# A change to a kernel

A Trainium2 kernel in raw Bass. Each change is traced through the code before it is run; then its result is given, and at the end why.

## The inputs

From the reference program:

~~~python
kernel_name = 'mk_gnn_preln_d4_gnn_r32_426ea2'
~~~

The reference program's inputs, by name, type and shape:

~~~text
x: float32 [3125, 128]
src: int32 [50000]
dst: int32 [50000]
edge_attr_64: float32 [50000, 64]
L0_gnn_W: float32 [128, 128]
L0_gnn_b: float32 [128]
L0_gnn_gamma: float32 [128]
L0_gnn_beta: float32 [128]
L1_gnn_Wq: float32 [128, 128]
L1_gnn_bq: float32 [128]
L1_gnn_Wk: float32 [128, 128]
L1_gnn_bk: float32 [128]
L1_gnn_Wv: float32 [128, 128]
L1_gnn_bv: float32 [128]
L1_gnn_We: float32 [64, 128]
L1_gnn_Wskip: float32 [128, 128]
L1_gnn_bskip: float32 [128]
L1_gnn_g1: float32 [128]
L1_gnn_b1: float32 [128]
L1_gnn_g2: float32 [128]
L1_gnn_b2: float32 [128]
L1_gnn_Wf1: float32 [128, 512]
L1_gnn_bf1: float32 [512]
L1_gnn_Wf2: float32 [512, 128]
L1_gnn_bf2: float32 [128]
L2_gnn_fc1_w: float32 [384, 128]
L2_gnn_attn_l1: float32 [3, 128]
L2_gnn_attn_r1: float32 [3, 128]
L2_gnn_res1_w: float32 [384, 128]
L2_gnn_bias1: float32 [3, 128]
L2_gnn_fc2_w: float32 [128, 384]
L2_gnn_attn_l2: float32 [1, 128]
L2_gnn_attn_r2: float32 [1, 128]
L2_gnn_res2_w: float32 [128, 384]
L2_gnn_bias2: float32 [1, 128]
L3_gnn_Wl0: float32 [128, 128]
L3_gnn_Wr0: float32 [128, 128]
L3_gnn_b0: float32 [128]
L3_gnn_g0: float32 [128]
L3_gnn_be0: float32 [128]
L3_gnn_rm0: float32 [128]
L3_gnn_rv0: float32 [128]
L3_gnn_Wl1: float32 [128, 128]
L3_gnn_Wr1: float32 [128, 128]
L3_gnn_b1: float32 [128]
L3_gnn_g1: float32 [128]
L3_gnn_be1: float32 [128]
L3_gnn_rm1: float32 [128]
L3_gnn_rv1: float32 [128]
~~~

## The kernel

This version passes the check below. Parts that the changes do not touch are left out, as marked.

~~~python
from contextlib import ExitStack
import concourse.bass as bass
import numpy as np
from concourse import mybir
F32 = mybir.dt.float32
BF16 = mybir.dt.bfloat16
I32 = mybir.dt.int32
ALU = mybir.AluOpType
ACT = mybir.ActivationFunctionType
AX_X = mybir.AxisListType.X
P = 128
N, E, D, ED = 3125, 50000, 128, 64
# ... lines 13 to 18 left out
GC = 4
NG = -(-E // (P * GC))
CH = NG * GC
EP = CH * P
QA = 4
CQ = CH // QA
# ... lines 25 to 29 left out
BANK = 512
UNROLL = 4
WEIGHTED = {"attn": (H1, C1, 0.25), "gat1": (H2, D, 1.0), "gat2": (1, D, 1.0)}
PASSES = tuple(WEIGHTED)
DG = 4
# ... lines 35 to 74 left out
assert NG % 2 == 0 and CH % QA == 0 and CQ <= P
# ... lines 76 to 79 left out
        self.sem = sem
# ... lines 81 to 83 left out
class RingSignal:
# ... lines 85 to 91 left out
    def of(self, r):
        return self.sems[r % self.ring]
    def at(self, p, g, before=0):
# ... lines 95 to 111 left out
        self.sem, self.n, self.place, self.seq = sem, 0, {}, {}
# ... lines 113 to 127 left out
def gnn_stack_kernel(nc, out, x, src, dst, edge_attr_64, **w):
    ctx = ExitStack()
    with ctx:
        def sb(name, shape, dt=F32):
            return ctx.enter_context(nc.sbuf_tensor(name, shape, dt))
        def sem(name):
            return ctx.enter_context(nc.semaphore(name))
        def hbm(name, shape, dt=F32):
            return nc.dram_tensor(name, shape, dt, kind="Internal").ap()
        esrc = hbm("esrc", [EP], I32)
        edst = hbm("edst", [P + EP], I32)
# ... lines 139 to 144 stand in the diff
                   "gat2": hbm("t_gat2", [NP, D + 1])}
        adj_hbm = hbm("adj_hbm", [NC, P, KEYS * P], BF16)
        starts = {"attn": hbm("starts_q", [EP + NP, D]), "gat1": hbm("starts_er1", [EP + NP, H2]),
                  "gat2": hbm("starts_er2", [EP + NP, 2])}
        er_tab = {"gat1": hbm("er_gat1", [NP, H2]), "gat2": hbm("er_gat2", [NP, 2])}
        ends = {p: hbm(f"ends_{p}", [EP + P + CH, width(p)]) for p in PASSES}
        ident = sb("ident", [P, P])
        ones = sb("ones", [P, P])
        upper = sb("upper", [P, P])
        iota_row = sb("iota_row", [P, P])
# ... lines 155 to 161 stand in the diff
        span_m = sb("span_m", [H1, 4, CH])
        spread = sb("spread", [H1, P])
        deg = sb("deg", [P, 2, NT])
# ... lines 165 to 171 left out
        ntmp_i = sb("ntmp_i", [P, 5, NT], I32)
        end_i = sb("end_i", [P, NT], I32)
        zrow = sb("zrow", [P, 392])
        pad_i = sb("pad_i", [P, 4], I32)
# ... lines 176 to 207 left out
        falls = sb("falls", [CQ, 1])
        unsorted_i = sb("unsorted_i", [1, 1], I32)
        rec = sb("rec", [P, 2, NT * H1])
        step_i = sb("step_i", [P, 3, NC], I32)
# ... lines 212 to 224 left out
        arena = sb("arena", [P, 29476])
# ... lines 226 to 233 left out
        q_b = place(9700, P, UNROLL, GC, D)
# ... lines 235 to 238 left out
        at_b = place(25132, P, UNROLL, GC, ED)
        at_t = place(26156, ED, 2, GC * P)
        brk_b = place(27180, PB * H1, UNROLL, P + 1)
# ... lines 242 to 257 left out
        first_rows = place(23384, CQ, QA, D)
        er_r = place(23896, CQ, QA, P * H2)
        goes_on = place(25432, CQ, QA, P)
        r_rows = place(9700, CQ, QA, wide_w)
        z_rows = place(11748, CQ, QA, wide_w)
        f_rows = place(13296, CQ, QA, wide_w)
# ... lines 264 to 277 left out
        work_at = vrow_at + NC * DG * D
        adj = carve(arena, {"adj": (P, (2, KEYS, P), BF16)})["adj"]
        adj_end = adj[:, (NC - 1) % 2, :, :].rearrange("p k s -> p (k s)")[:, 0:KEYS * LAST]
        early_steps = carve(arena, {"es": (P, (NC, P), I32), "ed": (P, (NC, P), I32), "key_i": (P, (NC, P), I32),
                                    "lo_s": (P, (NC, P), F32)}, vrow_at)
        es, ed, key_i, lo_s = (early_steps[k] for k in ("es", "ed", "key_i", "lo_s"))
        look = carve(arena, {"cmp": (P, (NC, CH - 1), F32), "val_i": (P, (CH,), I32), "val_f": (P, (CH,), F32),
                             }, 8000)
# ... lines 286 to 295 stand in the diff
        agg_t = carve(arena, {"agg_t": (P, (NP,), F32)})["agg_t"]
        ring_at = 25 * (D + 1) + 7
        ring = carve(arena, {"ring": (P, (RING, HI * DG * P), BF16)}, ring_at)["ring"]
# ... lines 299 to 304 left out
        sels = carve(arena, {"sel": (P, (SEL_W,), F32), "sel_b": (P, (SPAN_AT[NC],), BF16)}, work_at)
        sel_early, sel_b = sels["sel"], sels["sel_b"]
        by_dl = place(3200, DG, NGRP, DG)
        sel_of = {"gcn": sel_early, "sage1": sel_late, "sage2": sel_late}
        xs_of = {"gcn": xs0, "sage1": xs1, "sage2": xs1}
# ... lines 310 to 318 stand in the diff
        z_b = sb("z_b", [P, GC, H2])
        logit = sb("logit", [P, 2, PB * H1])
        dif = sb("dif", [P, 2, PB * H1])
        by_block = carve(h_sb[:, :, :].rearrange("p t c -> p (t c)"), {
            "src_k": (P, (CH,), I32), "dst_k": (P, (CH,), I32), "dst_kf": (P, (CH,), F32), "rank": (P, (CH,), F32),
            "rank_i": (P, (3, CH), I32), "pay": (P, (5, GC), I32), "attr_k": (P, (GC, ED), F32)})
# ... lines 325 to 328 left out
        ps = ctx.enter_context(nc.psum_tensor("ps", [P, 8 * BANK], F32))
        def bank(b, n=1):
            return ps[:, b * BANK:(b + n) * BANK]
# ... lines 332 to 337 left out
        LOADED = 16 * (20 + 3 + 10 + 3)
        s_small, s_src, s_ones = sem("s_small"), sem("s_src"), sem("s_ones")
        key_late = sem("key_late")
# ... lines 341 to 346 stand in the diff
        attr_in = RingSignal([sem(f"attr_in{i}") for i in range(4)], ("attn",))
        brk_in = RingSignal([sem(f"brk_in{i}") for i in range(4)], wp, n=NPR)
        same_in = RingSignal([sem(f"same_in{i}") for i in range(4)], wp)
        same_out = RingSignal([sem(f"same_out{i}") for i in range(4)], ("gcn",))
        dst_row_in = RingSignal([sem(f"dst_row_in{i}") for i in range(4)], ("gcn",))
# ... lines 352 to 362 left out
        built = sem("built")
        adj_done = sem("adj_done")
# ... lines 365 to 396 left out
        col_ps, col_ex, col_done, col_back, col_out = (sem(f"col_{k}") for k in ("ps", "ex", "done", "back", "out"))
# ... lines 398 to 438 left out
        chain("prep", ["consts", "pads", "iota_f", "look_lt", "look_sum", "look_ps", "look_i",
# ... lines 440 to 451 left out
        bnd_c, s_bnd = own_chain("s_bnd", ["ps", "sb", "link", "cont"])
        wt_c, s_wts = own_chain("s_wts", ["ps", "sb"])
        bn_c, s_bn = own_chain("s_bn", ["var", "sd", "rs", "a", "b1", "b2", "b3"])
        in_c, s_in = own_chain("s_in", ["ps", "by_dl", "tiny", "read", "cum_ps", "tot", "cum", "max", "scan", "ex", "last"])
# ... lines 456 to 464 left out
        def bc(ap, shape):
            return ap.to_broadcast(shape)
# ... lines 467 to 473 left out
            return xs0[:, TURNS[j][0]:TURNS[j][1], s * D:(s + 1) * D]
        def split_at(order, b):
            return [(step, j) for step, j in order.seq["n0"]
# ... lines 477 to 482 stand in the diff
            return v_late[:, ch % 2, 0:(DG if ch < NC - 1 else 1), :]
        SUM_BANKS = (4, 6, 1)
        TURN_BANK = {"attn": 2, "gat1": 3, "gat2": 3}
        def sum_bank(i):
            return SUM_BANKS[i % 3 if i < 2 * NG - 2 else i - (2 * NG - 2)]
        def sum_banks(i):
            return bank(sum_bank(i), 2).rearrange("p (b c) -> p b c", c=BANK)
# ... lines 490 to 509 left out
        firsts = {p: (i + 1) * 16 * QA for i, p in enumerate(PASSES)}
# ... lines 511 to 514 left out
        def _(sp):
# ... lines 516 to 527 left out
            edges(dst_r[:, 0:3, :], by_row(dst[0:3 * CQ * P], 3))
            edges(prev_r[:, 1:3, :], by_row(dst[CQ * P - 1:3 * CQ * P - 1], 2))
            edges(prev_r[1:CQ, 0, :], row_of_blocks(dst[P - 1:CQ * P - 1]))
# ... lines 531 to 534 left out
            listed(edst[P:P + E].rearrange("(a n) -> a n", a=16), dst.rearrange("(a n) -> a n", a=16))
            listed(esrc[0:E].rearrange("(a n) -> a n", a=16), src.rearrange("(a n) -> a n", a=16))
            sp.wait_ge(s_setup, 2)
            listed(edst[0:P].rearrange("(p a) -> p a", a=1), pad_i[:, 0:1])
            npad = EP - E
            for d_ap, o in ((esrc, 0), (edst, P)):
                listed(d_ap[o + E:o + E + P].rearrange("(p a) -> p a", a=1), pad_i[:, 1:2])
                listed(d_ap[o + E + P:o + EP].rearrange("(p a) -> p a", a=1), pad_i[0:npad - P, 1:2])
# ... lines 543 to 546 left out
            fill(eattr[EP - P:EP, :], zrow[:, 0:ED])
# ... lines 548 to 552 left out
            weights = [(t[:, :], w[k].rearrange("(a n) -> a n", a=1).to_broadcast([P, D]))
                       for k, t in rows.items() if k != "L2_gnn_bias2"]
            weights += [(b_qkv[:, i * D:(i + 1) * D], w[f"L1_gnn_{k}"].rearrange("(a n) -> a n", a=1).to_broadcast([P, D]))
                        for i, k in enumerate(("bq", "bk", "bv"))]
            weights += [(rows["L2_gnn_bias2"][:, :], w["L2_gnn_bias2"].to_broadcast([P, D])), (w0[:, :], w["L0_gnn_W"])]
# ... lines 558 to 562 left out
            weights += [(ends[p][EP:EP + P, :], zrow[:, 0:width(p)]) for p in PASSES]
# ... lines 564 to 567 left out
                sp.dma_start(d_ap, s_ap).then_inc(s_store, 16)
            def load_dst_row(g):
                r = g % UNROLL
# ... lines 571 to 578 stand in the diff
                sp.dma_start(same_hbm[g:g + 1].rearrange("g p (k c) -> (g p) k c", k=GC), same_b[:, r, :, :])\
                  .then_inc(same_out.of(r), 16)
            def store_adj(ch):
# ... lines 582 to 587 left out
            def zeros(t, parts, at, wide):
                n = EP * t.shape[1] // P // parts
                flat = t[0:EP, :].rearrange("(b p e) c -> b p (e c)", b=parts, p=P)
                sp.dma_start(flat[at].rearrange("p (a n) -> p a n", n=wide),
                             zrow[:, 0:wide].rearrange("p (a n) -> p a n", a=1).to_broadcast([P, n // wide, wide]))\
                  .then_inc(s_zero, 16)
# ... lines 594 to 599 stand in the diff
                for o, i in weights:
                    load(o, i)
            kept = 0
            for g in range(NG):
                store_same(g)
                if g + UNROLL < NG:
                    load_dst_row(g + UNROLL)
# ... lines 607 to 639 left out
            def edge_pass(p):
# ... lines 641 to 644 left out
                v_st = starts["attn"][0:EP, :].rearrange("(g k p) c -> g p k c", k=GC, p=P)
                cs = chains["s_" + p]
                sp.wait_ge(s_gather, scatters[p])
                if p == "attn":
                    sp.wait_ge(s_firsts, firsts[p])
                    sp.wait_ge(s_steps, cs.at("firsts"))
                    load(starts[p][0:EP, :].rearrange("(a t e) c -> t a e c", a=QA, e=P)[:, :, P - 1, :],
                         first_rows[:, :, 0:starts[p].shape[1]])
                else:
                    sp.wait_ge(s_store, stores[p])
                    sp.wait_ge(s_steps, cs.at("er_in"))
                    load(goes_on[:, :, :], breaks[0:CH, 0:P].rearrange("(a t) e -> t a e", a=QA))
                    load(er_r[:, :, 0:P * starts[p].shape[1]],
                         starts[p][0:EP, :].rearrange("(a t e) c -> t a (e c)", a=QA, e=P))
                landed()
                sp.sem_inc(s_steps, 1)
                def load_breaks(i):
                    if i >= UNROLL:
                        sp.wait_ge(max_done.sem, max_done.at(p, i, UNROLL))
                    v = breaks[i * PB:(i + 1) * PB, 0:P + 1].rearrange("k (a e) -> k a e", a=1)
                    sp.dma_start(brk_b[0:PB * heads, i % UNROLL, :],
                                 v.to_broadcast([PB, heads, P + 1])).then_inc(brk_in.of(i), 16)
                def load_group(g):
                    r = g % UNROLL
                    if g >= UNROLL:
                        sp.wait_ge(same_f_done.sem, same_f_done.at(p, g, UNROLL))
                    sp.dma_start(same_b[:, r, :, :], same_hbm[g].rearrange("p (k c) -> p k c", k=GC))\
                      .then_inc(same_in.of(g), 16)
                    if p == "attn":
                        if g >= UNROLL:
                            sp.wait_ge(attr_t_done.sem, attr_t_done.at(p, g, UNROLL))
                        sp.dma_start(at_b[:, r, :, :], v_attr[g]).then_inc(attr_in.of(g), 16)
                        if g >= UNROLL:
                            sp.wait_ge(dst_done.sem, dst_done.at(p, g, UNROLL))
                        sp.dma_start(q_b[:, r, :, :], v_st[g]).then_inc(starts_in.of(g), 16)
# ... lines 680 to 683 left out
                for g in (NG - 2, NG - 1):
                    sp.wait_ge(ends_out.of(g), ends_out.at(p, g))
# ... lines 686 to 729 left out
        def _(pool):
# ... lines 731 to 757 left out
            with pool.If(unsorted_pool > 0):
# ... lines 759 to 765 left out
                pool.dma_start(attr_given[E + P:EP, :], zrow[0:EP - E - P, 0:ED]).then_inc(s_sort_dma, 16)
                pool.dma_start(src_k[:, :], esrc.rearrange("(p i) -> p i", p=P)).then_inc(s_sort_dma, 16)
                pool.dma_start(dst_k[:, :], edst[P:P + EP].rearrange("(p i) -> p i", p=P)).then_inc(s_sort_dma, 16)
                g.iota(run[:, :].bitcast(I32), pattern=[[1, NP]], base=0, channel_multiplier=0).then_inc(s_sort_pool, 1)
# ... lines 770 to 792 left out
                pool.dma_start(src_r[:, :, :], esrc.rearrange("(a t e) -> t a e", a=QA, e=P)).then_inc(s_sort_dma, 16)
# ... lines 794 to 820 left out
            def scale_rows(stage, name, y, after, row):
                def step(j):
                    pool.wait_ge(act_o.sem, act_o.at(stage, after, j))
                    gt(tiles(y, j), tiles(y, j), fb(row, j), ALU.mult).then_inc(pool_o.sem, 1)
# ... lines 825 to 841 left out
            def edge_pass(p):
# ... lines 843 to 849 left out
                for n in range(NG):
# ... lines 851 to 854 left out
                    if n >= RB:
                        pool.wait_ge(rows_in.of(n), rows_in.at(p, n, 1))
                        pool.wait_ge(msg_done.sem, msg_done.at(p, n, RB))
                    for k in range(GC):
                        at = n * GC + k
                        g.indirect_dma_start(out=row_b[:, n % RB, k, 0:row_tab[p].shape[1]], out_offset=None,
                                             in_=row_tab[p],
                                             in_offset=bass.IndirectOffsetOnAxis(ap=src_i[:, at:at + 1], axis=0))\
                         .then_inc(rows_in.of(n), 16)
# ... lines 864 to 883 left out
        def _(act):
# ... lines 885 to 891 left out
            act.dma_start(dst_r[0:FULL - 3 * CQ, 3, :], by_blocks(dst[3 * CQ * P:FULL * P])).then_inc(s_edge_r, 16)
            act.dma_start(prev_r[0:FULL - 3 * CQ, 3, :], by_blocks(dst[3 * CQ * P - 1:FULL * P - 1])).then_inc(s_edge_r, 16)
            act.dma_start(dst_r[FULL - 3 * CQ:FULL - 3 * CQ + 1, 3, 0:tail], one_row(dst[FULL * P:E])).then_inc(s_edge_r, 16)
            act.dma_start(prev_r[FULL - 3 * CQ:FULL - 3 * CQ + 1, 3, 0:tail + 1], one_row(dst[FULL * P - 1:E]))\
               .then_inc(s_edge_r, 16)
            act.wait_ge(s_edge_r, EDGE_R)
            act.dma_start(src_r[:, 0:3, :], src[0:3 * CQ * P].rearrange("(a t e) -> t a e", a=3, e=P)).then_inc(s_src, 16)
            act.dma_start(src_r[0:FULL - 3 * CQ, 3, :], src[3 * CQ * P:FULL * P].rearrange("(t e) -> t e", e=P))\
               .then_inc(s_src, 16)
            act.dma_start(src_r[FULL - 3 * CQ:FULL - 3 * CQ + 1, 3, 0:tail], src[FULL * P:E].rearrange("(t e) -> t e", t=1))\
# ... lines 902 to 907 left out
            act.wait_ge(s_steps, chains["prep"].at("cast"))
# ... lines 909 to 921 left out
            act.dma_start(breaks[0:CH, 0:P].rearrange("(a t) e -> t a e", a=QA), brk_r[:, :, :]).then_inc(s_brk, 16)
            with nc.allow_non_contiguous_dma(reason="the break that opens the next block"):
                act.dma_start(breaks[0:CQ - 1, P:P + 1], brk_r[1:CQ, 0, 0:1]).then_inc(s_brk, 16)
# ... lines 925 to 930 stand in the diff
            i.then_inc(s_ln, 1)
            act.wait_ge(s_out, out_c.at("sqrt"))
            a.activation(norm[:, 0, :], norm[:, 0, :], ACT.Sqrt).then_inc(s_out, 1)
            def keys_copied(c0, c1, lo_bank, key_bank):
                for k, (tile, b) in enumerate(((lo_t, lo_bank), (key_t, key_bank))):
                    act.wait_ge(keys_ps, (1 if c0 == 0 else 3) + k)
                    copy(tile[:, c0:c1, :].rearrange("p c s -> p (c s)"), ps[:, b * BANK:b * BANK + (c1 - c0) * P])\
# ... lines 938 to 944 left out
                    i = a.activation(xs0[:, t, 0:D], h_sb[:, t, :], ACT.Copy, scale=norm[:, 0, t:t + 1])
                i.then_inc(act_o.sem, 1)
            def mid(j):
                act.wait_ge(dve_o.sem, dve_o.at("n0", "r1", j))
                copy(split_of(j, 1), tiles(hn, j)).then_inc(act_o.sem, 1)
            act.wait_ge(s_brk, BRKS)
            for b in range(NB):
                ch, at = b // PER, b % PER * BATCH
                act.wait_ge(built, b + 1)
                if b % PER == 0 and ch >= 2:
                    act.wait_ge(spmm_done, (ch - 1) * DG)
                    act.wait_ge(adj_out[ch % 2], 16 * (ch // 2))
# ... lines 957 to 981 left out
            def edge_pass(p):
                W = width(p)
                heads, nc_, scale = WEIGHTED[p]
                v_out = ends[p][0:EP, :].rearrange("(g k p) c -> g p k c", k=GC, p=P)
                def store_ends(g):
# ... lines 987 to 989 left out
                    act.dma_start(v_out[g], o_b[:, g % 2, 0:GC * W].rearrange("p (k c) -> p k c", k=GC))\
                       .then_inc(ends_out.of(g), 16)
# ... lines 992 to 1012 left out
                def same_f32(g):
                    act.wait_ge(same_in.of(g), same_in.at(p, g))
                    if g >= RB:
                        act.wait_ge(sum_done.sem, sum_done.at(p, g, RB))
                    copy(same_f[:, g % RB, :, :], same_b[:, g % UNROLL, :, :]).then_inc(same_f_done.sem, 1)
                def evac(g):
                    o = o_b[:, g % 2, 0:GC * W].rearrange("p (k c) -> p k c", k=GC)
                    if g >= 2:
                        act.wait_ge(ends_out.of(g), ends_out.at(p, g, 1))
# ... lines 1022 to 1026 left out
                    else:
                        act.wait_ge(sum_done.sem, sum_done.at(p, g))
                        s = bank(4, 2).rearrange("p (b c) -> p b c", c=BANK) if p == "attn" else sum_banks(g)
                        copy(o.rearrange("p (b k) c -> p b k c", b=2),
                             s.rearrange("p b (k c) -> p b k c", k=2)[:, :, :, 0:W]).then_inc(evac_done.sem, 1)
                if p in er_all:
# ... lines 1033 to 1035 left out
                    copy(er_c[:, :, 0:n].rearrange("p t c -> p c t"),
                         ps[:, 0:n * BANK].rearrange("p (c t) -> p c t", c=n)[:, :, 0:CH]).then_inc(s_steps, 1)
# ... lines 1038 to 1045 left out
                def out_rows(ch):
                    act.wait_ge(col_back, col_at(p, ch))
                    b = bank(ch % 2)[0:CQ, :]
                    if ch == 0:
                        copy(r_rows[:, :, heads * nc_:W], b[:, 0:QA * heads].rearrange("t (a h) -> t a h", a=QA)).then_inc(col_out, 1)
                    else:
                        copy(r_rows[:, :, (ch - 1) * P:ch * P], b.rearrange("t (a c) -> t a c", a=QA)).then_inc(col_out, 1)
# ... lines 1053 to 1169 left out
        def _(pe):
            mm = nc.tensor.matmul
            c = chains["prep"]
            pe.wait_ge(s_steps, c.at("look_ps"))
            mm(ps[0:1, 0:1], falls[:, :], ones[0:CQ, 0:1], start=True, stop=True).then_inc(s_steps, 1)
            pe.wait_ge(s_steps, c.at("sort_pool"))
            unsorted_pe = pe.value_load(unsorted_i[0:1, 0:1], min_val=0, max_val=EP)
            with pe.If(unsorted_pe > 0):
                for step, mat in (("pre", upper), ("tot", ones)):
                    pe.wait_ge(s_sort, sort_c.at(step))
                    for n0 in range(0, NP, BANK):
                        n1 = min(n0 + BANK, NP)
                        i = mm(ps[:, n0:n1], mat[:, :], held[:, n0:n1], start=True, stop=True)
# ... lines 1183 to 1185 left out
            for a in range(QA):
                mm(ps[:, a * CQ:(a + 1) * CQ], src_rf[:, a, :], ident[0:CQ, 0:CQ], start=True, stop=True)
                i = mm(ps[:, BANK + a * CQ:BANK + (a + 1) * CQ], dst_rf[:, a, :], ident[0:CQ, 0:CQ], start=True, stop=True)
            i.then_inc(s_steps, 1)
            pe.wait_ge(s_steps, c.end)
            mm(ps[:, 2 * BANK:2 * BANK + CH], bc(ident[:, 0:1], [P, P]), dst_f[:, :], start=True, stop=True)\
                .then_inc(last_ps, 1)
            for a in range(QA):
                mm(ps[0:CQ, 6 * BANK + 400 + a:6 * BANK + 401 + a], dst_f[:, a * CQ:(a + 1) * CQ], ident[:, P - 1:P],
                   start=True, stop=True)
# ... lines 1196 to 1201 stand in the diff
                pe.wait_ge(s_hot, turn + 1)
                for k in range(n):
                    i = mm(bank(7)[:, 0:NT], hot_lo[:, slot, k // 2, :, k % 2], hot_hi[:, slot, k // 2, :, k % 2],
# ... lines 1205 to 1207 left out
            def keys_of(c0, c1, lo_bank, key_bank):
                for tile, b in ((lo_s, lo_bank), (key_i, key_bank)):
                    for ch in range(c0, c1):
                        at = b * BANK + (ch - c0) * P
                        i = nc.tensor.transpose(ps[:, at:at + P], tile[:, ch, :].bitcast(F32) if tile is key_i else tile[:, ch, :],
                                                ident[:, :])
                    i.then_inc(keys_ps, 1)
            keys_of(0, SOON, 0, 1)
            def spmm(n, t0, t1):
# ... lines 1217 to 1225 left out
                for t in range(t0, t1):
                    lhs = adj[:, ch % 2, t * DG + dl, :] if ch < NC - 1 else adj_end[:, t * P:(t + 1) * P]
                    i = mm(bank(4 + n % 4)[:, 0:3 * D + 1], lhs, xs0[:, t, 0:3 * D + 1], start=t == 0, stop=t == NT - 1)
# ... lines 1229 to 1233 left out
            for b in range(NB):
# ... lines 1235 to 1237 left out
                for e in range(BATCH):
                    at = (b % 2 * 2 + e // 4) * BANK + e % 4 * KEYS
                    i = mm(ps[:, at:at + KEYS], hot_e[:, b % 3, e // 2, :, e % 2], hot_k[:, b % 3, e // 2, :, e % 2], start=True, stop=True)
# ... lines 1241 to 1247 left out
            def degrees(ch):
                for half in range(2):
                    a0, a1 = max(SPAN[ch][0], half * HALF), min(SPAN[ch][1], (half + 1) * HALF)
                    if a0 < a1:
                        off = SPAN_AT[ch] - SPAN[ch][0]
                        g0 = half * HALF
                        i = mm(bank(2 + half)[0:DG, a0 - g0:a1 - g0], vdeg[:, ch, :], sel_b[:, off + a0:off + a1],
# ... lines 1255 to 1273 left out
            def in_degrees():
                pe.wait_ge(s_in, in_c.at("tiny"))
                for t in range(NT):
                    m = min(P, NGRP * DG - t * P)
                    i = mm(bank(7)[0:m, t:t + 1], by_dl[:, :, :].rearrange("d g e -> d (g e)")[:, t * P:t * P + m],
                           ones[0:DG, 0:1], start=True, stop=True)
                i.then_inc(s_in, 1)
            def in_sums():
                pe.wait_ge(s_in, in_c.at("cum_ps"))
                mm(bank(6)[:, 0:NT], upper[:, :], deg[:, 1, :], start=True, stop=True)
                mm(bank(6)[:, 32:32 + NT], ones[:, :], deg[:, 1, :], start=True, stop=True).then_inc(s_in, 1)
# ... lines 1285 to 1333 left out
            def edge_pass(p):
# ... lines 1335 to 1347 left out
                def attr_t(g):
                    pe.wait_ge(attr_in.of(g), attr_in.at(p, g))
# ... lines 1350 to 1362 left out
                def dst_rows(g):
# ... lines 1364 to 1366 left out
                    pe.wait_ge(starts_in.of(g), starts_in.at(p, g))
# ... lines 1368 to 1592 left out
        def _(dve):
            v = nc.vector
            tt, ts, stt = v.tensor_tensor, v.tensor_scalar, v.scalar_tensor_tensor
            for t in (src_r, dst_r, prev_r):
                v.memset(t[96:CQ, QA - 1, :], NP - 1)
            v.memset(prev_r[0:1, 0, 0:1], -1).then_inc(s_ends, 1)
            dve.wait_ge(s_steps, chains["prep"].at("iota_f"))
            v.tensor_copy(iota_row[:, :], iota_i[:, :])
            v.tensor_copy(iota_two[:, :, :], bc(iota_i[:, :].rearrange("p (i a) -> p i a", a=1), [P, P, 2]))
# ... lines 1602 to 1606 left out
            v.tensor_copy(grp_row[:, :], grp_row[:, :].bitcast(I32)).then_inc(s_steps, 1)
            dve.wait_ge(s_edge_r, EDGE_R)
            c = chains["prep"]
            dve.wait_ge(s_steps, c.at("look_lt"))
            tt(brk_r[:, :, :], dst_r[:, :, :], prev_r[:, :, :], ALU.is_lt).then_inc(s_steps, 1)
            dve.wait_ge(s_steps, c.at("look_sum"))
            v.reduce_sum(falls[:, :], brk_r[:, :, :].rearrange("t a e -> t (a e)"), axis=AX_X).then_inc(s_steps, 1)
            dve.wait_ge(s_steps, c.at("look_i"))
            v.tensor_copy(unsorted_i[:, :], ps[0:1, 0:1]).then_inc(s_steps, 1)
            dve.wait_ge(s_steps, c.at("sort_pool"))
            unsorted_dve = dve.value_load(unsorted_i[0:1, 0:1], min_val=0, max_val=EP)
            with dve.If(unsorted_dve > 0):
                dve.wait_ge(s_sort, sort_c.at("hist"))
                v.memset(held[:, :], 0.0)
                v.tensor_copy(nodes[:, :], run[:, :].bitcast(I32))
                v.tensor_copy(dst_kf[:, :], dst_k[:, :]).then_inc(s_sort_dve, 1)
                dve.wait_ge(s_sort_dve, 1)
                with dve.Fori(0, CH) as i:
                    stt(held[:, :], nodes[:, :], dst_kf[:, bass.ds(i, 1)], held[:, :], ALU.is_equal, ALU.add)\
# ... lines 1626 to 1630 left out
                tt(run[:, :], ps[:, 0:NP], held[:, :], ALU.subtract).then_inc(s_sort_dve, 1)
# ... lines 1632 to 1634 left out
                v.tensor_tensor_scan(held[:, :], bc(ones[:, 0:1], [P, NP]), ps[:, 0:NP], 0.0, ALU.mult, ALU.add)\
                    .then_inc(s_sort_dve, 1)
                dve.wait_ge(s_sort_dve, CH + 3)
                tt(held[:, :], held[:, :], ps[:, 0:NP], ALU.subtract).then_inc(s_sort_dve, 1)
# ... lines 1639 to 1641 left out
                with dve.Fori(0, CH) as i:
                    stt(held[:, :], nodes[:, :], dst_kf[:, bass.ds(i, 1)], run[:, :], ALU.is_equal, ALU.mult)\
# ... lines 1644 to 1647 left out
                    stt(run[:, :], nodes[:, :], dst_kf[:, bass.ds(i, 1)], run[:, :], ALU.is_equal, ALU.add)\
# ... lines 1649 to 1658 left out
            dve.wait_ge(s_steps, c.at("cast"))
            dve.wait_ge(s_src, SRC_R)
            v.tensor_copy(src_rf[:, :, ::-1], src_r[:, :, :])
# ... lines 1662 to 1669 stand in the diff
            dve.wait_ge(last_ps, 1)
            v.tensor_copy(val_i[:, :], ps[:, 2 * BANK:2 * BANK + CH]).then_inc(step_cmp, 1)
            dve.wait_ge(step_cmp, 1)
            ts(val_i[:, :], val_i[:, :], 2, None, ALU.logical_shift_right).then_inc(step_cmp, 1)
            dve.wait_ge(step_cmp, 2)
            tt(val_f[:, :], val_i[:, :], block_i[:, :], ALU.add).then_inc(step_cmp, 1)
# ... lines 1676 to 1683 left out
            ts(step_i[:, 2, :], step_f[:, 1, :], 1.0, None, ALU.add).then_inc(step_idx, 1)
            dve.wait_ge(s_bits, bits_c.at("lo"))
            v.tensor_copy(lo_f[:, :], part_i[:, 0, :]).then_inc(s_bits, 1)
# ... lines 1687 to 1692 stand in the diff
                return tt(o, bc(iota_two[:, 0:parts, :].rearrange("p (a i) s -> p a i s", a=1), [P, n, parts, 2]),
                          bc(values.rearrange("p (a i s) -> p a i s", i=1, s=2), [P, n, parts, 2]), ALU.is_equal)
            def hot(turn):
# ... lines 1696 to 1699 left out
                for o, parts, k in ((hot_lo, P, lo_f), (hot_hi, NT, hi_f)):
# ... lines 1701 to 1703 left out
            for turn in range(HTURNS):
                hot(turn)
                if turn == 3 * HTURNS // 4:
                    dve.wait_ge(s_ln, ln_c.at("rs"))
# ... lines 1708 to 1713 stand in the diff
            ts(norm[:, 0, :], deg[:, 0, :], 1.0, None, ALU.max).then_inc(s_out, 1)
            def key_steps(c0, c1, done, last):
                def at(t):
                    return t[:, c0:c1, :]
                def first():
                    ts(at(lo_s).bitcast(I32), at(es), P - 1, None, ALU.bitwise_and)
                    ts(at(key_i), at(es), 7, 2, ALU.logical_shift_right, ALU.logical_shift_left).then_inc(done, 1)
                def second():
                    dve.wait_ge(done, 1)
                    v.tensor_copy(at(lo_s), at(lo_s).bitcast(I32))
# ... lines 1724 to 1728 left out
                def fourth():
                    dve.wait_ge(done, 3)
                    tt(at(es).bitcast(F32), at(ed),
                       bc(step_f[:, 2, c0:c1].rearrange("p (c a) -> p c a", a=1), [P, c1 - c0, P]), ALU.not_equal).then_inc(done, 1)
                def fifth():
                    dve.wait_ge(done, 4)
                    stt(at(key_i).bitcast(F32), at(es).bitcast(F32), 512.0, at(key_i), ALU.mult, ALU.add).then_inc(last, 1)
# ... lines 1736 to 1742 left out
            v.tensor_copy(first_i[:, :], bank(6)[0:CQ, 400:400 + QA])
# ... lines 1744 to 1747 left out
            def rest(j):
# ... lines 1749 to 1753 left out
                for t in range(*TURNS[j]):
                    i = stt(hn[:, t, :], h_sb[:, t, :], norm[:, 0, t:t + 1], xs0[:, t, 0:D], ALU.mult, ALU.subtract)
# ... lines 1756 to 1760 left out
            def bn_step(name):
                if name == "var":
                    dve.wait_ge(s_load, LOADED)
                    ts(b1c[:, 1, :], b1c[:, 0, :], -1.0, None, ALU.mult)
                    for i in range(2):
                        last = ts(bn_a[:, i, :], rows[f"L3_gnn_rv{i}"][:, :], EPS, None, ALU.add)
                else:
# ... lines 1768 to 1770 left out
                    else:
                        o, x0, y0, op = {"a": (bn_a, bn_a, "g", ALU.mult), "b1": (bn_b, "b", "rm", ALU.subtract),
                                         "b2": (bn_b, bn_b, bn_a, ALU.mult), "b3": (bn_b, bn_b, "be", ALU.add)}[name]
# ... lines 1774 to 1776 left out
            def spans(k):
                if k == 0:
                    dve.wait_ge(s_bnd, bnd_c.at("link"))
                    tt(span_m[:, 1, 1:CH], dst_fl[:, 0, 1:CH], dst_fl[:, 1, 0:CH - 1], ALU.is_equal)
                    tt(span_m[:, 0, :], dst_fl[:, 0, :], dst_fl[:, 1, :], ALU.is_equal).then_inc(s_bnd, 1)
                    dve.wait_ge(s_bnd, bnd_c.at("cont"))
                    tt(span_m[:, 0, :], span_m[:, 0, :], span_m[:, 1, :], ALU.mult).then_inc(s_bnd, 1)
                else:
                    dve.wait_ge(s_bnd, bnd_c.end)
                    ts(span_m[:, 2:4, :], span_m[:, 0:2, :], -1.0, BIG, ALU.add, ALU.mult)
                    v.tensor_copy(spread[:, :].rearrange("h (g c) -> h g c", c=C1),
                                  bc(ident[0:H1, 0:H1].rearrange("h (g c) -> h g c", c=1), [H1, H1, C1]))
# ... lines 1789 to 1799 left out
            def hot_steps(b):
# ... lines 1801 to 1803 left out
                lo = lo_t[:, at // P, at % P:at % P + BATCH]
                key = key_t[:, at // P, at % P:at % P + BATCH]
                one_hot(hot_e[:, b % 3, :, :, :], P, lo)
                one_hot(hot_k[:, b % 3, :, :, :], KEYS, key).then_inc(hot_done, 1)
            def same(g):
                r = g % UNROLL
# ... lines 1810 to 1817 stand in the diff
                if n < UNITS - 1:
                    v.tensor_copy(vdeg[:, n // DG, n % DG:n % DG + 1], bank(4 + n % 4)[:, 3 * D:3 * D + 1])
                else:
# ... lines 1821 to 1825 left out
            def sel(p):
                v.memset(sel_of[p][:, SPAN_AT[NC - 1]:SEL_W], 0.0).then_inc(sel_zero, 1)
                for ch in range(NC):
                    g0, g1 = SPAN[ch]
                    if ch < NC - 1:
                        i = ts(sel_of[p][:, SPAN_AT[ch]:SPAN_AT[ch + 1]], grp_row[:, 0:g1 - g0], step_f[:, 1, ch:ch + 1],
                               None, ALU.is_equal)
                    else:
                        dve.wait_ge(sel_zero, 1 if p == "gcn" else 2)
                        for d in range(DG):
                            rows_d, at = slice(d * LAST, (d + 1) * LAST), SPAN_AT[ch] + d * ENDW
                            i = ts(sel_of[p][rows_d, at:at + ENDW], grp_row[rows_d, 0:ENDW], step_f[rows_d, 1, ch:ch + 1],
                                   None, ALU.is_equal)
                    if p == "gcn":
                        i = ts(sel_b[:, SPAN_AT[ch]:SPAN_AT[ch + 1]], grp_row[:, 0:g1 - g0], step_f[:, 1, ch:ch + 1], None,
                               ALU.is_equal)
# ... lines 1842 to 1866 left out
            for half in range(2):
                i = tt(by_dl[:, half * HALF:(half + 1) * HALF, :],
                       bc(bank(2 + half)[0:DG, 0:HALF].rearrange("d (g e) -> d g e", e=1), [DG, HALF, DG]),
                       bc(ident[0:DG, 0:DG].rearrange("d (g e) -> d g e", g=1), [DG, HALF, DG]), ALU.mult)
# ... lines 1871 to 1880 left out
            v.tensor_tensor_scan(tot_x[:, :], ones[:, 0:NT], tot[:, :], 0.0, ALU.mult, ALU.add)
# ... lines 1882 to 1891 left out
            stt(n(1), cum[:, :], -1.0, n(0), ALU.add, ALU.mult).then_inc(s_idx, 1)
# ... lines 1893 to 1899 left out
            stt(n(2), n(2), float(-EP), n(0), ALU.add, ALU.mult).then_inc(s_idx, 1)
            dve.wait_ge(s_idx, c.at("end_i"))
            ts(n(2), n(2), float(EP), None, ALU.add).then_inc(s_idx, 1)
# ... lines 1903 to 1909 left out
            stt(n(4), n(3), float(P), n(4), ALU.mult, ALU.is_ge).then_inc(s_idx, 1)
            dve.wait_ge(s_idx, c.at("blk_m"))
            tt(n(4), n(4), n(0), ALU.mult).then_inc(s_idx, 1)
            dve.wait_ge(s_idx, c.at("blk_n"))
            stt(n(3), n(3), float(EP + P), n(2), ALU.add, ALU.subtract).then_inc(s_idx, 1)
            dve.wait_ge(s_idx, c.at("gi_m"))
            tt(n(3), n(3), n(4), ALU.mult).then_inc(s_idx, 1)
# ... lines 1917 to 1928 left out
            ts(n(6), n(6), float(EP), None, ALU.add).then_inc(s_idx, 1)
# ... lines 1930 to 1932 left out
            tt(n(7), n(7), n(0), ALU.mult).then_inc(s_idx, 1)
# ... lines 1934 to 1939 left out
            def edge_pass(p):
# ... lines 1941 to 1943 left out
                def terms(g):
                    r = g % RB
                    dve.wait_ge(rows_in.of(g), rows_in.at(p, g))
                    if g >= 1:
                        dve.wait_ge(logit_done.sem, logit_done.at(p, g, 1))
                    if p == "attn":
# ... lines 1950 to 1955 left out
                        tt(prod[:, :, :], row_b[:, r, :, 0:D], bank((3, 7)[g % 2]).rearrange("p (k c) -> p k c", k=GC),
                           ALU.mult).then_inc(prod_done.sem, 1)
# ... lines 1958 to 1975 left out
                def maxima(i):
                    s = i % 2
                    dve.wait_ge(logit_t_done.sem, logit_t_done.at(p, i))
                    dve.wait_ge(brk_in.of(i), brk_in.at(p, i))
# ... lines 1980 to 1996 left out
                def messages(g):
# ... lines 1998 to 2009 left out
                    tt(m[:, :, 0:heads * nc_].rearrange("p k (h c) -> p k h c", h=heads), rows_v, e, ALU.mult).then_inc(msg_done.sem, 1)
                if p != "attn":
# ... lines 2012 to 2015 left out
                    ts(goes_on[:, :, :], goes_on[:, :, :], 0.0, None, ALU.is_equal).then_inc(er_flag, 1)
# ... lines 2017 to 2049 left out
                tt(ex_h[0:heads, ::3, :], ex_h[0:heads, ::3, :], span_m[0:heads, 0:2, :], ALU.mult).then_inc(span_dve, 1)
                after(5)
                steps = 5
                for ch in range(col_chunks(p) + 1):
# ... lines 2054 to 2062 left out
                    tt(t, e[:, 2, :], f, ALU.mult).then_inc(span_dve, 1)
                    after(steps + 1)
                    v.tensor_tensor_scan(sc, e[:, 0, :], u, 0.0, ALU.mult, ALU.add).then_inc(span_dve, 1)
                    after(steps + 2)
                    tt(u[:, 1:CH], e[:, 3, 1:CH], sc[:, 0:CH - 1], ALU.mult).then_inc(span_dve, 1)
# ... lines 2068 to 2093 left out
            def offset(stage, k, after):
                def step(j):
                    t0, t1 = TURNS[j]
                    dve.wait_ge(dve_o.sem, dve_o.at(stage, after, j))
                    stt(nm[:, k, t0:t1], mv[:, k, t0:t1, 0], -1.0, rs[:, k, t0:t1], ALU.mult, ALU.mult).then_inc(dve_o.sem, 1)
# ... lines 2099 to 2123 left out
            def weighted(p):
# ... lines 2125 to 2142 left out
                def num(j):
# ... lines 2144 to 2146 left out
                    tt(o, n, bc(r1, [P, count(j), heads, nc_]), ALU.mult).then_inc(dve_o.sem, 1)
# ... lines 2148 to 2258 left out
~~~

## The check

Each version is built for the chip and then run in the instruction-level simulator with its race detector on. The run must end, and the outputs must be finite and agree with the reference within bounds. A version can fail by a data race, a semaphore race, a deadlock, NaN or inf, wrong values, a read of memory that it has not written, or a refusal by the build. The simulator fills memory that was never written with NaN and refuses most reads of bytes that still belong to an earlier tile. The race detector takes semaphore waits and drains, with what follows from them, as order. Queue order serves between TensorE's matmuls and transposes, except in the row-tile case below; on another engine it does not order a compute instruction's write after an earlier compute instruction's read, whatever the distance. It also counts as data races, when nothing orders them, two engines on one PSUM bank and 32-partition quadrant, reads included; two matmuls from different row tiles of one tiling mode into one bank and quadrant; and two Pool instructions in which different Q7 cores both read or both write the same 16 partitions, the cores being counted from each operand's start partition. A wait on an engine's compute instruction covers its earlier compute instructions. Most reads of SBUF or PSUM bytes last written under another tensor's name are refused, padding included.

## Change 1, to the kernel above

~~~diff
--- before.py
+++ after.py
@@ -139,6 +139,7 @@
         attr_given = hbm("attr_given", [EP, ED])
         eattr = hbm("eattr", [EP, ED])
         breaks = hbm("breaks", [CH + 1, P + 2])
+        erank = hbm("erank", [EP], BF16)
         same_hbm = hbm("same_hbm", [NG, P, GC * P], BF16)
         q_tab = hbm("q_tab", [NP, D])
         row_tab = {"attn": hbm("t_attn", [NP, 2 * D]), "gat1": hbm("t_gat1", [NP, D + H2]),
@@ -155,7 +156,7 @@
         iota_i = sb("iota_i", [P, P], I32)
         dst_f = sb("dst_f", [P, CH])
         src_i = sb("src_i", [P, CH], I32)
-        dst_i = sb("dst_i", [P, CH], I32)
+        rank_two = sb("rank_two", [P, CH, 2], BF16)
         start_i = sb("start_i", [P, NT], I32)
         node_i = sb("node_i", [P, NT], I32)
         first_i = sb("first_i", [CQ, QA], I32)
@@ -286,10 +287,9 @@
         cmp, val_i, val_f = (look[k] for k in ("cmp", "val_i", "val_f"))
         work = carve(arena, {"iota_two": (P, (P, 2), BF16), "room": (P, (P * (BATCH - 2) // 2,), F32), "lo_t": (P, (NC, P), BF16), "key_t": (P, (NC, P), BF16),
                              "hot_e": (P, (3, BATCH // 2, P, 2), BF16), "hot_k": (P, (3, BATCH // 2, KEYS, 2), BF16),
-                             "dst_row": (P, (UNROLL, GC, P), I32)}, work_at)
-        iota_two, lo_t, key_t, hot_e, hot_k, dst_row = (
-            work[k] for k in ("iota_two", "lo_t", "key_t", "hot_e", "hot_k", "dst_row"))
-        block_i = dst_row[:, 0, :, :].rearrange("p k e -> p (k e)")[:, 0:CH]
+                             "dst_row": (P, (UNROLL, GC, P), BF16), "block_i": (P, (CH,), I32)}, work_at)
+        iota_two, lo_t, key_t, hot_e, hot_k, dst_row, block_i = (
+            work[k] for k in ("iota_two", "lo_t", "key_t", "hot_e", "hot_k", "dst_row", "block_i"))
         hist_at = work_at + P * BATCH // 2 + NC * P
         hists = carve(arena, {"hot_lo": (P, (2, WIDE // 2, P, 2), BF16), "hot_hi": (P, (2, WIDE // 2, NT, 2), BF16)}, hist_at)
         hot_lo, hot_hi = hists["hot_lo"], hists["hot_hi"]
@@ -310,9 +310,10 @@
         prep = carve(agg, {k: (CQ, (QA, P), dt) for k, dt in (("src_r", I32), ("dst_r", I32), ("prev_r", I32),
                                                               ("src_rf", F32), ("dst_rf", F32), ("brk_r", F32))}
                      | {"part_i": (P, (2, CH), I32),
-                        "lo_f": (P, (CH,), BF16), "hi_f": (P, (CH,), BF16)})
+                        "lo_f": (P, (CH,), BF16), "hi_f": (P, (CH,), BF16),
+                        "rank_r": (CQ, (QA, P), F32), "rank_b": (CQ, (QA, P), BF16)})
         src_r, dst_r, prev_r, src_rf, dst_rf, brk_r = (prep[k] for k in ("src_r", "dst_r", "prev_r", "src_rf", "dst_rf", "brk_r"))
-        part_i, lo_f, hi_f = (prep[k] for k in ("part_i", "lo_f", "hi_f"))
+        part_i, lo_f, hi_f, rank_r, rank_b = (prep[k] for k in ("part_i", "lo_f", "hi_f", "rank_r", "rank_b"))
         dst_fl = span_m[:, 2:4, :]
         raw = place(6500, P, 16, D)
         same_b = sb("same_b", [P, UNROLL, GC, P], BF16)
@@ -341,6 +342,7 @@
         s_ends = sem("s_ends")
         s_hot = sem("s_hot")
         s_hist = sem("s_hist")
+        rank_done, rank_ps, rank_out = sem("rank_done"), sem("rank_ps"), sem("rank_out")
         wp = tuple(WEIGHTED)
         rows_in = RingSignal([sem(f"rows_in{i}") for i in range(RB)], wp, GC)
         starts_in = RingSignal([sem(f"starts_in{i}") for i in range(4)], ("attn",))
@@ -477,6 +479,8 @@
                     if SPLIT_AT[step] + 3 * j // 2 == b]
         def nodes_of(ap, j):
             return ap[..., TURNS[j][0] * P:TURNS[j][1] * P]
+        def ranks_of(g):
+            return erank[g * GC * P:(g + 1) * GC * P].rearrange("(a n) -> a n", a=1).to_broadcast([P, GC * P])
         def units(ch):
             return slice(ch * DG, ch * DG + (DG if ch < NC - 1 else 1))
         def rows_of(ch):
@@ -571,8 +575,7 @@
                 if g >= UNROLL:
                     sp.wait_ge(same_done.sem, same_done.at("gcn", g, UNROLL))
                 sp.dma_start(dst_row[:, r, :, :].rearrange("p k e -> p (k e)"),
-                             edst[P + g * GC * P:P + (g + 1) * GC * P].rearrange("(a n) -> a n", a=1)
-                             .to_broadcast([P, GC * P])).then_inc(dst_row_in.of(r), 16)
+                             ranks_of(g)).then_inc(dst_row_in.of(r), 16)
             def store_same(g):
                 r = g % UNROLL
                 sp.wait_ge(same_done.sem, same_done.at("gcn", g))
@@ -594,6 +597,7 @@
             sp.wait_ge(step_idx, 1)
             sp.wait_ge(s_edges, EDGES)
             sp.wait_ge(s_steps, chains["prep"].end)
+            sp.wait_ge(rank_out, 16)
             for g in range(UNROLL):
                 load_dst_row(g)
             with nc.allow_non_contiguous_dma(reason="biases as columns"):
@@ -925,6 +929,8 @@
                 act.dma_start(breaks[CQ - 1:CH - 1, P:P + 1].rearrange("(a t) e -> t a e", t=CQ), brk_r[:, 1:QA, 0:1])\
                    .then_inc(s_brk, 16)
                 act.dma_start(breaks[CH - 1:CH, P:P + 1], ntmp[0:1, 8, 0:1]).then_inc(s_brk, 16)
+            act.wait_ge(rank_done, 2)
+            act.dma_start(erank.rearrange("(a t e) -> t a e", a=QA, e=P), rank_b[:, :, :]).then_inc(rank_out, 16)
             act.wait_ge(s_ln, ln_c.at("h"))
             for t in range(NT):
                 i = a.activation(h_sb[:, t, :], x_sb[:, t, :], ACT.Relu, scale=rs[:, 1, t:t + 1], bias=nm[:, 1, t:t + 1])
@@ -1196,6 +1202,10 @@
             mm(ps[0:H1, 6 * BANK:6 * BANK + CH], bc(ident[:, P - 1:P], [P, H1]), dst_f[:, :], start=True, stop=True)
             mm(ps[0:H1, 7 * BANK + 64:7 * BANK + 64 + CH], bc(ident[:, 0:1], [P, H1]), dst_f[:, :], start=True, stop=True)\
                 .then_inc(s_bnd, 1)
+            pe.wait_ge(rank_done, 1)
+            for a in range(QA):
+                i = mm(bank(3)[:, a * CQ:(a + 1) * CQ], rank_r[:, a, :], ident[0:CQ, 0:CQ], start=True, stop=True)
+            i.then_inc(rank_ps, 1)
             pe.wait_ge(step_cmp, 1)
             for turn in range(HTURNS):
                 slot, n = turn % 2, min(WIDE, CH - turn * WIDE)
@@ -1662,8 +1672,7 @@
             v.tensor_copy(dst_rf[:, :, ::-1], dst_r[:, :, :]).then_inc(s_steps, 1)
             dve.wait_ge(s_steps, c.at("cols_i"))
             v.tensor_copy(dst_f[:, :], ps[:, BANK:BANK + CH]).then_inc(s_steps, 1)
-            v.tensor_copy(src_i[:, :], ps[:, 0:CH])
-            v.tensor_copy(dst_i[:, :], ps[:, BANK:BANK + CH]).then_inc(s_small, 1)
+            v.tensor_copy(src_i[:, :], ps[:, 0:CH]).then_inc(s_small, 1)
             dve.wait_ge(s_small, 1)
             ts(part_i[:, 0, :], src_i[:, :], P - 1, None, ALU.bitwise_and)
             ts(part_i[:, 1, :], src_i[:, :], 7, None, ALU.logical_shift_right).then_inc(s_bits, 1)
@@ -1687,6 +1696,11 @@
             v.tensor_copy(hi_f[:, :], part_i[:, 1, :]).then_inc(s_bits, 1)
             tt(brk_r[:, :, :], dst_r[:, :, :], prev_r[:, :, :], ALU.not_equal).then_inc(s_bits, 1)
             dve.wait_ge(s_bits, bits_c.at("brk2"))
+            for a in range(QA):
+                i = v.tensor_tensor_scan(rank_r[:, a, ::-1], ones[0:CQ, :], brk_r[:, a, :], 0.0, ALU.mult, ALU.add)
+            i.then_inc(rank_done, 1)
+            dve.wait_ge(rank_done, 1)
+            v.tensor_copy(rank_b[:, :, :], rank_r[:, :, :]).then_inc(rank_done, 1)
             ts(brk_r[:, :, :], brk_r[:, :, :], -BIG, None, ALU.mult).then_inc(s_bits, 1)
             def one_hot(o, parts, values):
                 n = o.shape[1]
@@ -1708,6 +1722,8 @@
                     v.reciprocal(rs[:, 1, :], sd[:, 1, :]).then_inc(s_ln, 1)
                     dve.wait_ge(s_ln, ln_c.at("nm"))
                     tt(nm[:, 1, :], nm[:, 0, :], rs[:, 1, :], ALU.mult).then_inc(s_ln, 1)
+            dve.wait_ge(rank_ps, 1)
+            v.tensor_copy(rank_two[:, :, :], bc(bank(3)[:, 0:CH].rearrange("p (c s) -> p c s", s=1), [P, CH, 2]))
             dve.wait_ge(s_hist, HTURNS)
             v.tensor_copy(deg[:, 0, :], bank(7)[:, 0:NT]).then_inc(s_out, 1)
             dve.wait_ge(s_out, out_c.at("max"))
@@ -1810,8 +1826,10 @@
                 dve.wait_ge(dst_row_in.of(r), dst_row_in.at("gcn", g))
                 if g >= UNROLL:
                     dve.wait_ge(same_out.of(r), same_out.at("gcn", g, 1))
-                tt(same_b[:, r, :, :], dst_row[:, r, :, ::-1],
-                   bc(dst_i[:, g * GC:(g + 1) * GC].rearrange("p (k c) -> p k c", c=1), [P, GC, P]), ALU.is_equal)\
+                tt(same_b[:, r, :, :].rearrange("p k (i s) -> p k i s", s=2),
+                   dst_row[:, r, :, :].rearrange("p k (i s) -> p k i s", s=2),
+                   bc(rank_two[:, g * GC:(g + 1) * GC, :].rearrange("p k (i s) -> p k i s", i=1), [P, GC, P // 2, 2]),
+                   ALU.is_equal)\
                     .then_inc(same_done.sem, 1)
             def v_row(n):
                 dve.wait_ge(spmm_done, n + 1)
~~~

### Trace

1. The diff in order.
 - HBM: `erank` [EP] BF16 is new.
 - SBUF: `dst_i` is replaced by `rank_two` [P, CH, 2] BF16.
 - Arena: `dst_row` becomes BF16, and `block_i` gets its own field behind it.
 - `prep`, carved from `agg`: `rank_r` and `rank_b` are appended.
 - Semaphores `rank_done`, `rank_ps` and `rank_out`, and the helper `ranks_of`, are new.
 - SP: `load_dst_row` reads `erank`, after a wait on `rank_out`.
 - ACT: one DMA stores `rank_b` to `erank`.
 - PE: four matmuls go into bank 3.
 - DVE: the `dst_i` copy goes; four scans, the `rank_b` copy and the `rank_two` copy come; the compare in `same` is rewritten.

2. Sizes. E = 50000 gives NG = 98, CH = 392, CQ = 98, EP = 50176. `dst_i` took 392*4 = 1568 bytes per partition and `rank_two` takes 392*2*2 = 1568, so there is no growth. `dst_row` took 8192 bytes; now it takes 4096, and `block_i` takes 1568, which makes 5664. The new `block_i` lies at bytes 4096 to 5664 of the old `dst_row` extent, so it reaches no new arena bytes. In `prep` the old fields take 6*2048 + 3136 + 1568 = 16992 bytes; the new ones add 2048 + 1024, making 20064. The declaration of `agg` and the other views of it are left out, so that fit cannot be formed.

3. Does `hists` reach the moved `block_i`? `hist_at` is the start of `hot_e`. The batch matmuls use banks `b % 2 * 2 + e // 4`, four banks over two parities, which fits BATCH = 8. KEYS is then 100, and `hot_e` plus `hot_k` take 1536 + 1200 = 2736 words before `dst_row`. WIDE is left out. `block_i` is read in the `val_f` add, before any `hot(turn)`, and DVE later waits on `step_cmp` and `s_bits`, which cover that read. `block_i` no longer shares bytes with slot 0, so the DMA loads cannot hit it either.

4. Rank values. `brk_r` is `dst_r not_equal prev_r`, 0 or 1 in F32. The scan `ones * state + brk_r` counts breaks within one block. If a block starts with a break and has one every third edge, the ranks are 1,1,1,2,2,2,...; the highest possible is 128, exact in BF16. Within a sorted block, equal rank is the same as equal destination. The scan restarts for each `a`, and each partition is one block of 128. Row 97 of `a = 3` has `dst_r` and `prev_r` both NP-1, so all its ranks are 0 and all its edges match, as their destinations did. Row 96 breaks at the tail, where dst is NP-1 and prev is the last real destination.

5. Is the reversal consistent? `dst_rf[:, :, ::-1]` makes partition p of `dst_f` hold edge 127-p. `rank_r[:, a, ::-1]` writes edge e at 127-e. The matmul by `ident` gives partition p, column a*98+t the rank of edge 127-p. `rank_b` is copied unreversed from `rank_r`, so `erank[block*128 + i]` holds edge 127-i. The old row was read with `::-1`, also edge 127-i; the new read has no `::-1`. For i = 0 both give edge 127. Values agree.

6. DMA shapes. The store view `(a t e) -> t a e` is 98 x 4 x 128, as is `rank_b`, both BF16. The block number is a*98+t, matching the matmul column. For g = 0 the load takes erank 0..511; for g = 50, 25600..26111; for g = 97, 49664..50175, the end of EP. No cast occurs, which matters as the Trainium skill on DMA allows casts only on the GpSimd path.

7. Order on DVE. The scans follow `dve.wait_ge(s_bits, bits_c.at("brk2"))`, so `brk_r` has landed. `ones` is read by PE in the `falls` matmul after the s_steps wait alone; DVE has waited for `look_i` and `cols_i`, which follow that matmul. The last scan increments `rank_done` to 1 and DVE waits for 1 before `rank_b`. That wait also covers the scans' reads of `brk_r` before the in-place `ts(brk_r, ..., -BIG, ...)`. The copy raises it to 2. Only DVE increments it, in order, so the waits for 1 and 2 have single meanings.

8. PE and bank 3. PE waits for `rank_done` 1, then writes `bank(3)[:, 0:392]` in four pieces with K = 98, columns up to 3*98+98 = 392, one bank. Could an earlier reader of bank 3 still run? In the sort branch DVE reads ps[:, 0:NP], but those reads precede the scans on DVE. `val_i` uses bank 2. The following histogram matmuls use bank 7.

9. Could a later PE write to bank 3 overtake `rank_two`'s read? `keys_of(0, SOON, 0, 1)` writes banks 0 and 1, and the batch matmuls reach bank 3 afterwards. Their inputs come from `key_steps` and `hot_steps` on DVE, after the `rank_two` copy. A wait for those results covers the earlier read. The particular wait before `keys_of` is left out, but the keys do not exist earlier, and `hot_done` must precede the batch matmuls.

10. `rank_two` itself: the copy has no increment. The next DVE copy, `deg`, increments `s_out`, and `dve.wait_ge(s_out, out_c.at("max"))` follows, covering it before `same(0)`. The Trainium skill on VectorE says back-to-back DVE reads may be stale without such a wait; here it exists. PSUM source to BF16 SBUF is a legal read.

11. Deadlock question: PE now stops for `rank_done` ahead of `hot`. The scans precede `hot(0)` on DVE, and `hot(0)` is what PE needed already, so DVE needs nothing from PE beyond `last_ps`. ACT's wait for 2 is met before the hot turns, ahead of the `s_ln` waits. SP waits for `rank_out` 16, given by that single ACT DMA. ACT has issued the `breaks` DMAs before it and needs no later SP load to reach it in the printed lines. No cycle.

12. Reuse of `rank_b` and `rank_r` bytes in `agg`. PE's read of `rank_r` is covered by DVE's `rank_ps` wait. The `erank` store's read of `rank_b` is covered once DVE waits `dst_row_in`, since SP issued that load after `rank_out`. The first later writer of `agg` is left out. This remains the least visible place.

13. The compare in `same`: output and row are [P, 4, 64, 2]; `rank_two[:, 4g:4g+4, :]` becomes [P, 4, 1, 2], broadcast to 64. Both copies in s are equal, so each element compares with its block's rank. Slot reuse by `same_done` and `same_out` is unchanged. Removing `dst_i` keeps one increment of `s_small`, on the `src_i` copy.

14. No printed line yields a fault. The riskiest new accesses are DVE's read of bank 3, closed by `dve.wait_ge(rank_ps, 1)` and its place before the key steps, and the `agg` extension, whose later users are unseen. The forecast is a pass.

Verdict before the run: it passes the check (chance of passing: 77 in 100).

### Result

The version failed with a data race.

~~~text
RaceCondition: Single-core race (core 0)
WRITE(arena) without proper synchronization with prior op READ(arena) that updates rank_out to 16, but this WRITE only waited on rank_out >= 0. The prior op is SDMA packets on HWDGE queue of Activation (qActDynamicHW) engines 0,1,2,3,4,5,6,7,8,9,10,11,12,13 (#13 on engine 0).
Prior Instruction I-7329 : ACT DMACopy wait:S[rank_done]>=2 out=[dt.bfloat16@erank_set:[[128, 98], [12544, 4], [1, 128]]] in=[dt.bfloat16@arena_set+9520:[[58952, 98], [128, 4], [1, 128]]] queue=qActDynamicHW mode=Copy oob_is_err=True cce_op=AluOpType.bypass single_packet=False ant_dge_precooked=True  update:S[rank_out]+=16
Current Instruction I-7364 : ACT Activation wait:S[built]>=1 out=[dt.bfloat16@arena_set:[[58952, 128], [128, 100], [1, 8]]] in=[dt.float32@ps_set:[[4096, 128], [1, 100], [512, 2], [100, 4]], 0, 1, 0] func=ActivationFunctionType.Copy  update:S[adj_done]++1
~~~

## Trying a fix

The current instruction is the ACT Activation that waits on `built` >= 1 and writes 100 keys by 8 steps from arena offset 0. The prior operation is the ACT DMA that reads `rank_b` from BF16 offset 9520, byte 19040, and raises `rank_out` to 16. In `prep`, `rank_b` follows 16992 + 2048 bytes, so it ends at byte 20064. One half of `adj` takes 100*128*2 = 25600 bytes, so the first batch's write crosses it. ACT issued the DMA, but issue is not completion; its `built` and `s_brk` waits say nothing of this transfer. Step 12 relied on waits of SP and DVE, which do not lead to this write. The change's `erank` store set it off. A repair can make ACT wait for 16 before the batches. The place beside `act.wait_ge(s_brk, BRKS)` delays it longest. The PE and DVE reads of `rank_r` are already ordered by `built` and `rank_done`.

~~~diff
--- before.py
+++ after.py
@@ -955,4 +955,5 @@
                 copy(split_of(j, 1), tiles(hn, j)).then_inc(act_o.sem, 1)
             act.wait_ge(s_brk, BRKS)
+            act.wait_ge(rank_out, 16)
             for b in range(NB):
                 ch, at = b // PER, b % PER * BATCH
~~~

The wait puts the full `rank_out` count before every ACT write of `adj`, so the `erank` store has finished reading `rank_b`. The only increment is that DMA's 16, whose sole gate is `rank_done` >= 2, already reached, so no cycle appears. No space changes. The remaining risk is a left-out user of bytes 16992 to 20064 or of the moved `block_i`; the later printed users follow the batches. A pass is likely. Chance of passing: 88 in 100.

The patched version failed with a data race.

~~~text
RaceCondition: Single-core race (core 0)
WRITE(arena) without proper synchronization with prior op READ(arena) which is DVE instruction #635, but this WRITE is only synchronized with DVE instructions through #634.
Prior Instruction I-24878 : DVE TensorTensor wait:S[same_out1]>=384 out=[dt.bfloat16@same_b_set+512:[[2048, 128], [1, 512]]] in=[dt.bfloat16@arena_set+55058:[[58952, 128], [1, 512]], dt.bfloat16@rank_two_set+776:[[784, 128], [2, 4], [0, 64], [1, 2]]] op=AluOpType.is_equal  update:S[same_done]++1
[cut]
~~~

### A second try, on top of the first

The first race is gone; a second one it hid shows. The message's prior read is `same(97)`: `rank_two` offset 776 = 97*8, `dst_row` slot 1 at BF16 offset 55058. The writer is cut, but its order stops at DVE #634, one short of #635. Offset 55058 is word 27529, so `dst_row` starts at word 27273. With I32 slots of 512 words, slot 1 began at 27785; BF16 slots of 256 words move it to 27529..27785, inside old slot 0, whose last user was group 96. A writer of those words needed no order after group 97; likely it is a later arena user in left-out lines. `brk_b`, words 27180 to 27696, now meets slot 1 too, though SP waits `same_done` first. Keeping the old slot starts restores each slot's order. A separate `block_i` behind them would end at 29713, beyond 29476, so it must overlay slot 0 again.

~~~diff
--- before.py
+++ after.py
@@ -288,8 +288,10 @@
         work = carve(arena, {"iota_two": (P, (P, 2), BF16), "room": (P, (P * (BATCH - 2) // 2,), F32), "lo_t": (P, (NC, P), BF16), "key_t": (P, (NC, P), BF16),
                              "hot_e": (P, (3, BATCH // 2, P, 2), BF16), "hot_k": (P, (3, BATCH // 2, KEYS, 2), BF16),
-                             "dst_row": (P, (UNROLL, GC, P), BF16), "block_i": (P, (CH,), I32)}, work_at)
-        iota_two, lo_t, key_t, hot_e, hot_k, dst_row, block_i = (
-            work[k] for k in ("iota_two", "lo_t", "key_t", "hot_e", "hot_k", "dst_row", "block_i"))
+                             "dst_row": (P, (UNROLL, 2, GC, P), BF16)}, work_at)
+        iota_two, lo_t, key_t, hot_e, hot_k, dst_row = (
+            work[k] for k in ("iota_two", "lo_t", "key_t", "hot_e", "hot_k", "dst_row"))
+        dst_row = dst_row[:, :, 0, :, :]
         hist_at = work_at + P * BATCH // 2 + NC * P
+        block_i = carve(arena, {"block_i": (P, (CH,), I32)}, hist_at + 3 * (BATCH // 2) * (P + KEYS))["block_i"]
         hists = carve(arena, {"hot_lo": (P, (2, WIDE // 2, P, 2), BF16), "hot_hi": (P, (2, WIDE // 2, NT, 2), BF16)}, hist_at)
         hot_lo, hot_hi = hists["hot_lo"], hists["hot_hi"]
~~~

Each BF16 slot now fills the first half of its old I32 slot, so every group's reads stay in bytes whose later writers were already ordered after that group. The field again takes 8192 bytes and ends at word 29321. `block_i` starts at 27273, over slot 0 as before the change, where SP's `step_idx` wait precedes the first load. The remaining risks are the carve's left-out handling of the extra dimension and a further hidden race in `agg`. Chance of passing: 87 in 100.

The patched version passed the check.

The run passes with both patches together: run 1 shows that the wait removes the first race, while the layout was not run without that wait. It confirms that the old slot starts are enough, not who the second writer was; that stayed a guess at left-out lines. The patched version was not run on a chip.

Both faults are cured by real order, a completion wait and the old slot starts. ACT gives up overlap of its first batch copies with the `erank` store, and the compact `dst_row` and separate `block_i` field are given up; BF16 ranks and the new compare stay.

"so it must overlay slot 0 again" is false. The end at 29713 rules out only a place behind the slots. With the old starts kept, the 392 words also fit over another slot of 512 words, such as slot 1 at 27785..28177, whose first load comes after the same `step_idx` wait. That place was not run.

"The place beside `act.wait_ge(s_brk, BRKS)` delays it longest" is false too: inside the loop, after the `built` wait of the first batch, is later still.

## Why change 1 failed

Two faults of the change stood one behind the other. For the first, the rule comes from the check and the Trainium skill on DMA: issue order does not finish a DMA, its full semaphore count does. Before the change, `act.wait_ge(s_brk, BRKS)` protected the same loop for `brk_r`, the source of three of ACT's four `breaks` stores; the new DMA does not increment that semaphore.

For the second, the rule is that an order belongs to bytes, not to a slot number. A wait on an engine's compute instruction covers its earlier compute instructions and no later one. In the old layout, writers of slot 0's bytes had to follow group 96 only, and slot 1's bytes belonged to group 97. Halving the element size moved the last reader into the first range, with no wait edited and no byte beyond the old extent used.

A chip has no ordering for the `erank` store here either, so overwritten ranks could reach `erank` and spoil `same_b`; how often timing would expose it is not run.

The trace in hindsight. Step 12 is where the first fault was missed: "The `erank` store's read of `rank_b` is covered once DVE waits `dst_row_in`". That assumed the next writer of those bytes sits behind DVE's wait. The writer is ACT itself. Step 11 looked at ACT's new DMA only for deadlock and never followed ACT forward. The printed `adj = carve(arena, ...)` with no offset, and the wait on `s_brk` right before `for b in range(NB)`, were the signs. That `agg` starts where `adj` does stands in left-out lines; the offset 9520 in the message shows it.

Steps 2 and 3 missed the second fault. They followed `block_i` to its new bytes and found the extent no larger, which holds, but did not recount where each slot of `dst_row` lands once its elements are two bytes wide. Step 13 then called slot reuse unchanged; that is true of `same_done` and `same_out` within the ring, and says nothing of the arena's later users. Step 14's forecast of a pass rested on these. The patched version needed both repairs; the rank and reversal arguments hold.

To carry over. When a DMA is added whose source lies in a shared arena, find each engine's next write to those bytes, the issuing engine's included, and require that the write is ordered after that DMA's read is complete, for instance after its full count, by a wait of its own engine or through another engine that has waited for it; a neighbouring wait such as the one on `s_brk`, which the new DMA does not increment and whose DMAs were issued before it, does not cover it. When a ring in such an arena changes its element size, recount each slot's bytes, and check the last group to use each against the later users of those bytes.
